# Per-parity completion semaphores for the prefetched context and residual loads in a software-pipelined mLSTM cross-attention and FFN kernel

A Trainium2 kernel in raw Bass, reviewed for correctness before it was run.

## The reference

~~~python
import numpy as np
import jax
import jax.numpy as jnp
def _softmax(x, axis=-1):
    return jax.nn.softmax(x, axis=axis)
def _gelu(x):
    return jax.nn.gelu(x, approximate=True)
def _silu(x):
    return jax.nn.silu(x)
def _sigmoid(x):
    return jax.nn.sigmoid(x)
def _layernorm(x, axis=-1, eps=1e-05):
    m = jnp.mean(x, axis=axis, keepdims=True)
    v = jnp.var(x, axis=axis, keepdims=True)
    return (x - m) / jnp.sqrt(v + eps)
def _scatter_add(tgt, idx, src, axis=0):
    return tgt.at[idx].add(src)
def _segment_sum(src, seg, n):
    return jax.ops.segment_sum(src, seg, n)
kernel_name = 'mk_xattn_ffn_d1_seqx_r4_3c2c3c'
def setup_inputs(seed: int=0):
    np.random.seed(seed)
    _w = jnp.asarray
    def _rec_inputs():
        import jax
        import jax.numpy as jnp
        _rk = jax.random.key(seed)
        x = -0.0002928 + 1 * jax.random.normal(jax.random.fold_in(_rk, 1), (16, 256, 256), jnp.float32)
        _lenS = 256 - jax.random.randint(jax.random.fold_in(_rk, 7), (16,), 0, max(1, 256 // 4) + 1, jnp.int32)
        _lenS2 = 256 - jax.random.randint(jax.random.fold_in(_rk, 8), (16,), 0, max(1, 256 // 4) + 1, jnp.int32)
        _ctx_1024P = jax.random.normal(jax.random.fold_in(_rk, 11), (16, 16, 256), jnp.float32)
        _ctx_1024c = jax.random.dirichlet(jax.random.fold_in(_rk, 511), 0.3 * jnp.ones((16,), jnp.float32), (16, 256))
        _ctx_1024t = jnp.einsum('bsk,bkd->bsd', _ctx_1024c, _ctx_1024P)
        _ctx_1024t = _ctx_1024t * jax.lax.rsqrt(jnp.mean(jnp.square(_ctx_1024t)) + 1e-12) * 0.953939
        ctx_1024 = -1.39393e-06 + 0.999914 * (_ctx_1024t + 0.3 * jax.random.normal(jax.random.fold_in(_rk, 611), (16, 256, 256), jnp.float32))
        return (x, ctx_1024)
    x, ctx_1024 = _rec_inputs()
    def _L0_xattn_setup():
        import jax, jax.numpy as jnp
        import numpy as np
        B, S, DIM, NH = (2, 512, 256, 8)
        DH = DIM // NH
        GATE_SOFT_CAP = 15.0
        BACKEND_EPS = 5e-05
        NORM_EPS = 1e-06
        def _mlstm_parallel(q, k, v, i_pre, f_pre):
            log_fg = jax.nn.log_sigmoid(f_pre)
            lf_cs = jnp.cumsum(log_fg, axis=-1)
            lf = jnp.concatenate([jnp.zeros_like(lf_cs[..., :1]), lf_cs], axis=-1)
            log_d = lf[..., 1:, None] - lf[..., None, 1:] + i_pre[..., None, :]
            t_idx = jnp.arange(q.shape[2])
            mask = t_idx[:, None] >= t_idx[None, :]
            log_d = jnp.where(mask, log_d, -jnp.inf)
            m = jnp.max(log_d, axis=-1, keepdims=True)
            d_mat = jnp.exp(log_d - m)
            scores = jnp.einsum('bhtd,bhsd->bhts', q, k) * (1.0 / np.sqrt(DH))
            s_mat = scores * d_mat
            denom = jnp.maximum(jnp.abs(jnp.sum(s_mat, axis=-1, keepdims=True)), jnp.exp(-m)) + BACKEND_EPS
            return jnp.einsum('bhts,bhsd->bhtd', s_mat, v) / denom
        key = jax.random.key(seed)
        kq, kk, kv, kw = jax.random.split(key, 4)
        q = jax.random.normal(kq, (B, S, DIM), dtype=jnp.float32)
        k = jax.random.normal(kk, (B, S, DIM), dtype=jnp.float32)
        v = jax.random.normal(kv, (B, S, DIM), dtype=jnp.float32)
        ifgate_w = 0.02 * jax.random.normal(kw, (2 * NH, 3 * DIM), dtype=jnp.float32)
        ifgate_b = jnp.concatenate([jnp.full((NH,), -10.0, dtype=jnp.float32), jnp.linspace(3.0, 6.0, NH, dtype=jnp.float32)])
        outnorm_w = jnp.zeros((DIM,), dtype=jnp.float32)
        return {'q': q, 'k': k, 'v': v, 'ifgate_w': ifgate_w, 'ifgate_b': ifgate_b, 'outnorm_w': outnorm_w}
    _L0_xattn_all = _L0_xattn_setup()
    _L0_xattn_in = {k: v for k, v in _L0_xattn_all.items() if k in ('ifgate_w', 'ifgate_b', 'outnorm_w')}
    del _L0_xattn_all
    def _L0_ffn_setup():
        import jax, jax.numpy as jnp
        import numpy as np
        D_IN, D_HID = (256, 1024)
        def _ternary(key, shape):
            return jax.random.randint(key, shape, -1, 2).astype(jnp.float32)
        def _tlin(x, w, s):
            return jnp.einsum('bsi,oi->bso', x, w) * s
        key = jax.random.key(seed)
        ks = jax.random.split(key, 12)
        inv = lambda fan: 1.0 / np.sqrt(fan).astype(np.float32)
        return {'x': jax.random.normal(ks[0], (4, 512, D_IN), dtype=jnp.float32), 'w1_w': _ternary(ks[1], (D_HID, D_IN)), 'w1_s': jax.random.uniform(ks[2], (D_HID,), dtype=jnp.float32) * inv(D_IN), 'w2_w': _ternary(ks[3], (D_HID, D_IN)), 'w2_s': jax.random.uniform(ks[4], (D_HID,), dtype=jnp.float32) * inv(D_IN), 'h1_w': _ternary(ks[5], (D_HID, D_HID)), 'h1_s': jax.random.uniform(ks[6], (D_HID,), dtype=jnp.float32) * inv(D_HID), 'h2_w': _ternary(ks[7], (D_HID, D_HID)), 'h2_s': jax.random.uniform(ks[8], (D_HID,), dtype=jnp.float32) * inv(D_HID), 'w3_w': _ternary(ks[9], (D_IN, D_HID)), 'w3_s': jax.random.uniform(ks[10], (D_IN,), dtype=jnp.float32) * inv(D_HID)}
    _L0_ffn_all = _L0_ffn_setup()
    _L0_ffn_in = {k: v for k, v in _L0_ffn_all.items() if k in ('w1_w', 'w1_s', 'w2_w', 'w2_s', 'h1_w', 'h1_s', 'h2_w', 'h2_s', 'w3_w', 'w3_s')}
    del _L0_ffn_all
    return {'x': x, 'ctx_1024': ctx_1024, 'L0_xattn_ifgate_w': _L0_xattn_in['ifgate_w'], 'L0_xattn_ifgate_b': _L0_xattn_in['ifgate_b'], 'L0_xattn_outnorm_w': _L0_xattn_in['outnorm_w'], 'L0_ffn_w1_w': _L0_ffn_in['w1_w'], 'L0_ffn_w1_s': _L0_ffn_in['w1_s'], 'L0_ffn_w2_w': _L0_ffn_in['w2_w'], 'L0_ffn_w2_s': _L0_ffn_in['w2_s'], 'L0_ffn_h1_w': _L0_ffn_in['h1_w'], 'L0_ffn_h1_s': _L0_ffn_in['h1_s'], 'L0_ffn_h2_w': _L0_ffn_in['h2_w'], 'L0_ffn_h2_s': _L0_ffn_in['h2_s'], 'L0_ffn_w3_w': _L0_ffn_in['w3_w'], 'L0_ffn_w3_s': _L0_ffn_in['w3_s']}
def reference(x, ctx_1024, L0_xattn_ifgate_w, L0_xattn_ifgate_b, L0_xattn_outnorm_w, L0_ffn_w1_w, L0_ffn_w1_s, L0_ffn_w2_w, L0_ffn_w2_s, L0_ffn_h1_w, L0_ffn_h1_s, L0_ffn_h2_w, L0_ffn_h2_s, L0_ffn_w3_w, L0_ffn_w3_s):
    import jax
    import jax.numpy as jnp
    def _L0_xattn_ref(q, k, v, ifgate_w, ifgate_b, outnorm_w):
        import jax, jax.numpy as jnp
        import numpy as np
        B, S, DIM, NH = (2, 512, 256, 8)
        DH = DIM // NH
        GATE_SOFT_CAP = 15.0
        BACKEND_EPS = 5e-05
        NORM_EPS = 1e-06
        def _mlstm_parallel(q, k, v, i_pre, f_pre):
            log_fg = jax.nn.log_sigmoid(f_pre)
            lf_cs = jnp.cumsum(log_fg, axis=-1)
            lf = jnp.concatenate([jnp.zeros_like(lf_cs[..., :1]), lf_cs], axis=-1)
            log_d = lf[..., 1:, None] - lf[..., None, 1:] + i_pre[..., None, :]
            t_idx = jnp.arange(q.shape[2])
            mask = t_idx[:, None] >= t_idx[None, :]
            log_d = jnp.where(mask, log_d, -jnp.inf)
            m = jnp.max(log_d, axis=-1, keepdims=True)
            d_mat = jnp.exp(log_d - m)
            scores = jnp.einsum('bhtd,bhsd->bhts', q, k) * (1.0 / np.sqrt(DH))
            s_mat = scores * d_mat
            denom = jnp.maximum(jnp.abs(jnp.sum(s_mat, axis=-1, keepdims=True)), jnp.exp(-m)) + BACKEND_EPS
            return jnp.einsum('bhts,bhsd->bhtd', s_mat, v) / denom
        b, s, dim = q.shape
        gate_in = jnp.concatenate([q, k, v], axis=-1)
        pre = gate_in @ ifgate_w.T + ifgate_b
        pre = GATE_SOFT_CAP * jnp.tanh(pre / GATE_SOFT_CAP)
        i_pre = pre[..., :NH].transpose(0, 2, 1)
        f_pre = pre[..., NH:].transpose(0, 2, 1)
        qh = q.reshape(b, s, NH, DH).transpose(0, 2, 1, 3)
        kh = k.reshape(b, s, NH, DH).transpose(0, 2, 1, 3)
        vh = v.reshape(b, s, NH, DH).transpose(0, 2, 1, 3)
        h = _mlstm_parallel(qh, kh, vh, i_pre, f_pre)
        rrms = jax.lax.rsqrt(jnp.mean(h * h, axis=-1, keepdims=True) + NORM_EPS)
        gain = (1.0 + outnorm_w).reshape(1, NH, 1, DH)
        h = h * rrms * gain
        return h.transpose(0, 2, 1, 3).reshape(b, s, dim)
    def _L0_ffn_ref(x, w1_w, w1_s, w2_w, w2_s, h1_w, h1_s, h2_w, h2_s, w3_w, w3_s):
        import jax, jax.numpy as jnp
        import numpy as np
        D_IN, D_HID = (256, 1024)
        def _ternary(key, shape):
            return jax.random.randint(key, shape, -1, 2).astype(jnp.float32)
        def _tlin(x, w, s):
            return jnp.einsum('bsi,oi->bso', x, w) * s
        h = jax.nn.silu(_tlin(x, w1_w, w1_s)) * _tlin(x, w2_w, w2_s)
        h = jax.nn.gelu(_tlin(h, h1_w, h1_s), approximate=False)
        h = jax.nn.gelu(_tlin(h, h2_w, h2_s), approximate=False)
        return _tlin(h, w3_w, w3_s)
    x = x + _L0_xattn_ref(_layernorm(x, axis=-1), ctx_1024, ctx_1024, L0_xattn_ifgate_w, L0_xattn_ifgate_b, L0_xattn_outnorm_w)
    x = x + _L0_ffn_ref(_layernorm(x, axis=-1), L0_ffn_w1_w, L0_ffn_w1_s, L0_ffn_w2_w, L0_ffn_w2_s, L0_ffn_h1_w, L0_ffn_h1_s, L0_ffn_h2_w, L0_ffn_h2_s, L0_ffn_w3_w, L0_ffn_w3_s)
    return x
_drawn_inputs = setup_inputs
def setup_inputs(seed=0):
    import zlib
    import numpy as np
    out = dict(_drawn_inputs(seed))
    spreads = {'L0_xattn_outnorm_w': (0.0, 0.1)}
    factors = {}
    for name, (base, spread) in spreads.items():
        noise = np.random.default_rng([zlib.crc32(name.encode()), seed]).standard_normal(out[name].shape)
        drawn = base * np.exp(spread * noise) if base else spread * noise
        out[name] = jnp.asarray(drawn.astype(out[name].dtype))
    for name, factor in factors.items():
        out[name] = (out[name] * factor).astype(out[name].dtype)
    return out
~~~

## The kernel before

This version failed with a semaphore race:

~~~text
SemaphoreRace: SP (I-59) increments semaphore 127:s_ctxT from 16 to 32 and is not ordered after Activation (I-516)'s wait for it >= 16, which can be met by SP (I-54) (incremented it to 16) and also by this update: on hardware the wait may pass after either.
~~~

Parts that the change does not touch are left out, as marked.

~~~python
from contextlib import ExitStack
import numpy as np
import concourse.bass as bass
from concourse import mybir
ALU = mybir.AluOpType
ACT = mybir.ActivationFunctionType
AX = mybir.AxisListType
F32 = mybir.dt.float32
F32R = mybir.dt.float32r
BF16 = mybir.dt.bfloat16
I32 = mybir.dt.int32
P = 128
BATCH, SEQ, DIM = 16, 256, 256
HEADS, DH = 8, 32
HID = 1024
TILES = SEQ // P
CH = DIM // P
KH = HID // P
ROWGRP = P // DH
DV = DH + 1
CAP = 15.0
SCORE_SCALE = float(1.0 / np.sqrt(DH))
BACKEND_EPS, RMS_EPS, LN_EPS = 5e-05, 1e-06, 1e-05
MASKED = 1e30
RSQRT_SEED = 0x5F3759DF
W = 2
PAIRS = BATCH // W
NT = W * SEQ
Q = W * TILES
BH = W * HEADS
UNIT = 1024
# ... lines 32 to 36 left out
UNITS = UNIT_W3 + KH * DIM // UNIT
COLS = UNITS * UNIT
LOADS = ((0, 2), (0, 2), (1, 2), (1, 2), (1, 1), (1, 3), (2, 4), (2, 4), (3, 2))
LAYERS = 4
GELU = 4
STAGE = 4
ROW_G, ROW_FLOOR, ROW_CHUNK = 0, 32, 64
ROWS = ROW_CHUNK + BH
GATE_COLS = ROW_FLOOR + BH
ROW_LOW = 64
SPLIT_COLS = ROW_LOW + GATE_COLS
SPLIT_WIDTH = SPLIT_COLS + HEADS
RSQRT_STEPS = 11
NORM_STEPS = 3 + RSQRT_STEPS
MIX_STEPS = 8 + RSQRT_STEPS + 1
GATE_STEPS = 3
SCAN_STEPS = 6
RESIDUAL_STEPS = 3
MASK_STEPS = W * CH
EXP_STEPS = W * CH
SMAT_STEPS = W * ROWGRP
def build(nc, x, ctx_tok, ctx_t, gate_w, gate_b, outnorm_w, w_cols, scales, w3_s, out):
    with ExitStack() as stack:
        def sb(name, shape, dt=F32):
            return stack.enter_context(nc.sbuf_tensor(name, shape, dt))
        def sem(name):
            return stack.enter_context(nc.semaphore(name))
        x1_kept = nc.dram_tensor("x1_kept", [PAIRS, P, Q, DIM], F32, kind="Internal").ap()
        m_rows = nc.dram_tensor("m_rows", [BH, SEQ], F32, kind="Internal").ap()
# ... lines 66 to 68 left out
        z2_hi, z2_lo = h_hi[1][:, 0:CH], h_lo[1][:, 0:CH]
        keys_hi, keys_lo = h_hi[0][:, 4:4 + CH], h_lo[0][:, 4:4 + CH]
        normed_hi, normed_lo = h_hi[0][:, 6:6 + CH], h_lo[0][:, 6:6 + CH]
        decay = sb("decay", [P, BH * SEQ])
        stage = decay
        h_sq = decay[:, 0:Q * DIM]
        gw_in = decay[:, 0:3 * CH * 2 * HEADS].rearrange("p (c g) -> p c g", g=2 * HEADS)
        gw = decay[:, 128:128 + 2 * CH * 2 * HEADS].rearrange("p (c g) -> p c g", g=2 * HEADS)
        work = sb("work", [P, GELU, NT])
        xs = [sb(f"xs{n}", [P, Q, DIM]) for n in range(2)]
        z = sb("z", [P, Q, DIM])
        zT_buf = sb("zT", [P, CH, NT])
        ctxT_buf = sb("ctxT", [P, CH, NT])
        v_aug = sb("v_aug", [P, Q, HEADS, DV])
        rows = sb("rows", [ROWS, SEQ])
        state = sb("state", [P, W * HEADS * DV])
        num = sb("num", [P, Q * HEADS * DV])
        cols = sb("cols", [P, TILES, ROWS])
        e_cols = sb("e_cols", [P, TILES, 2, BH])
        floor = sb("floor", [P, W, TILES, HEADS])
        k_wt = num[:, 0:W * HEADS * DH].rearrange("p (b h d) -> p b h d", b=W, d=DH)
        heads = num[:].rearrange("p (n e) -> p n e", e=DV)
        z2 = num[:, 0:Q * DIM].rearrange("p (q d) -> p q d", q=Q)
        y_tmp = num[:, 0:Q * DIM].rearrange("p (b n) -> p b n", b=W)
        w3s_b = sb("w3s_b", [P, DIM])
        gain_b = sb("gain_b", [P, DIM])
        ident = sb("ident", [P, P])
        future = sb("future", [P, P])
        head_mask = sb("head_mask", [P, CH, ROWGRP, DV])
        gw_split = sb("gw_split", [P, 2 * CH, SPLIT_WIDTH], F32R)
        scl = sb("scl", [P, 4, KH])
        gb_in = sb("gb_in", [GATE_COLS, 1])
        gb = sb("gb", [GATE_COLS, 1])
        stats = sb("stats", [P, Q, 6])
        mv = sb("mv", [P, Q, 2])
        nw = sb("nw", [P, 4, Q])
        rms = sb("rms", [P, 4, Q * HEADS])
        den = sb("den", [P, 2, Q * HEADS])
        inexact = sb("inexact", [P, UNITS])
        inexact_sum = sb("inexact_sum", [P, 1])
        general = sb("general", [1, 1], I32)
        ones = sb("ones", [P, 1])
        ps_f = stack.enter_context(nc.psum_tensor("ps_f", [P, 4, NT], F32))
        ps_a = stack.enter_context(nc.psum_tensor("ps_a", [P, 4, NT], F32))
        s_alone = sem("s_alone")
        s_gb0 = sem("s_gb0")
        s_cleared = sem("s_cleared")
        s_const = sem("s_const")
        s_layer_const = sem("s_layer_const")
        s_gain = sem("s_gain")
        s_gw = sem("s_gw")
        s_gw_split = sem("s_gw_split")
        s_gb = sem("s_gb")
        s_ident = sem("s_ident")
        s_wgt = [sem(f"s_wgt{n}") for n in range(LAYERS)]
        s_raw = [sem(f"s_raw{n}") for n in range(2)]
        s_inexact = sem("s_inexact")
        s_inexact_sum = sem("s_inexact_sum")
        s_inexact_all = sem("s_inexact_all")
        s_general = sem("s_general")
        s_unit = [sem(f"s_unit{n}") for n in range(STAGE)]
        s_x1in = sem("s_x1in")
        s_zin = sem("s_zin")
        s_xin = sem("s_xin")
        s_ctxT = sem("s_ctxT")
        s_v = sem("s_v")
        s_norm1 = sem("s_norm1")
        s_z = sem("s_z")
        s_zT = sem("s_zT")
        s_zTe = sem("s_zTe")
        s_keys_hi = sem("s_keys_hi")
        s_keys_lo = sem("s_keys_lo")
        s_zhi = sem("s_zhi")
        s_zlo = sem("s_zlo")
        s_gate = sem("s_gate")
        s_gate_low = sem("s_gate_low")
        s_gate_sum = sem("s_gate_sum")
        s_gact = sem("s_gact")
        s_scan = sem("s_scan")
        s_mst = sem("s_mst")
        s_mall = [sem(f"s_mall{n}") for n in range(W)]
        s_colT = sem("s_colT")
        s_cols = sem("s_cols")
        s_ecols = sem("s_ecols")
        s_floor = sem("s_floor")
        s_mask = sem("s_mask")
        s_exp = sem("s_exp")
        s_qk = sem("s_qk")
        s_smat = sem("s_smat")
        s_kwt = sem("s_kwt")
        s_st = sem("s_st")
        s_state = sem("s_state")
        s_pv = sem("s_pv")
        s_farmm = sem("s_farmm")
        s_far = sem("s_far")
        s_near = sem("s_near")
        s_num = sem("s_num")
        s_mix = sem("s_mix")
        s_resid = sem("s_resid")
        s_x1kept = sem("s_x1kept")
        s_norm2 = sem("s_norm2")
        s_z2 = sem("s_z2")
        s_z2T = sem("s_z2T")
        s_z2hi = sem("s_z2hi")
        s_z2lo = sem("s_z2lo")
        s_ab = sem("s_ab")
        s_silu = sem("s_silu")
        s_hf = sem("s_hf")
        s_hi1 = sem("s_hi1")
        s_lo1 = sem("s_lo1")
        s_mm = sem("s_mm")
        s_gelu = sem("s_gelu")
        s_hi = sem("s_hi")
        s_lo = sem("s_lo")
        s_ymm = sem("s_ymm")
        s_ysc = sem("s_ysc")
        s_y = sem("s_y")
        s_out = sem("s_out")
        def first(j):
            return isinstance(j, int) and j == 0
        def early(j):
            return isinstance(j, int) and j == 1
        def zT(j):
            return work[:, 0:CH] if first(j) else zT_buf[:]
        def ctxT(j):
            return work[:, CH:2 * CH] if first(j) else ctxT_buf[:]
        def spare(j, n):
            return xs[1][:].rearrange("p q d -> p (q d)")[:, n * SEQ:(n + 1) * SEQ]
        def gate_low(j):
            return spare(j, 0)[0:GATE_COLS] if early(j) else decay[0:GATE_COLS, Q * DIM:Q * DIM + SEQ]
        def gate_sum(j):
            return spare(j, 1)[0:GATE_COLS] if early(j) else decay[0:GATE_COLS, Q * DIM + SEQ:Q * DIM + 2 * SEQ]
        def f_row(j):
            return spare(j, 2)[0:BH] if early(j) else state[0:BH, 0:SEQ]
        def m_row(j):
            return spare(j, 3)[0:BH] if early(j) else state[0:BH, SEQ:2 * SEQ]
        def gate_bank(j, n):
            return ps_f[:, n] if early(j) else ps_a[:, n]
        def resident(i):
            return xs[i % 2] if isinstance(i, int) else xs[0]
        def turn_of(i):
            return 2 * i % 4 if isinstance(i, int) else 0
        def reuse(eng, semaphore, value):
            if not (isinstance(value, int) and value <= 0):
                eng.wait_ge(semaphore, value)
        def score_tiles(b):
            return decay[:, b * HEADS * SEQ:(b + 1) * HEADS * SEQ].rearrange("p (c r n) -> p c r n", c=CH, r=ROWGRP)
        def decay_of(b, h, t):
            at = ((b * HEADS + h) * TILES + t) * P
            return decay[:, at:at + P]
        ORDER = [u for n in range(N_W1) for u in (UNIT_W1 + n, UNIT_W2 + n)] + list(range(UNIT_H1, UNITS))
        PER_SLOT = [len(range(n, UNITS, STAGE)) for n in range(STAGE)]
        def weights_in(eng, layer):
            eng.wait_ge(s_wgt[layer], 16 * sum(n == layer for n, _ in LOADS))
        def unit_landed(i, u):
            q = ORDER.index(u)
            return s_unit[q % STAGE], 16 * (PER_SLOT[q % STAGE] * i + q // STAGE + 1)
        def if_general(eng, path):
            eng.wait_ge(s_general, 1)
            with eng.If(eng.value_load(general[0:1, 0:1]) != 0):
                with eng.Fori(0, PAIRS) as i:
                    path(i)
        block = stack.enter_context(nc.Block())
        def raw(n):
            return decay[:, n % 2 * 3 * UNIT // 2:n % 2 * 3 * UNIT // 2 + UNIT]
        def marks(n):
            return decay[:, n % 2 * 3 * UNIT // 2 + UNIT:(n % 2 + 1) * 3 * UNIT // 2].bitcast(BF16)
        @block.sync
        def _(sp):
            def load_z(j):
                reuse(sp, s_zT, j)
                sp.dma_start(z[:], x[j]).then_inc(s_zin, 16)
            def load_ctxT(j):
                reuse(sp, s_qk, W * (j - 1) if j > 1 else 0)
                sp.dma_start(ctxT(j), ctx_t[j]).then_inc(s_ctxT, 16)
            def load_v(j):
                reuse(sp, s_pv, Q * j)
                reuse(sp, s_kwt, j)
                sp.dma_start(v_aug[:], ctx_tok[j]).then_inc(s_v, 16)
            def load_x(j):
                if early(j):
                    sp.wait_ge(s_scan, SCAN_STEPS * 2)
                    sp.wait_ge(s_mst, 16 * 2)
                reuse(sp, s_out, 16 * (j - 1))
                sp.dma_start(xs[j % 2][:], x[j]).then_inc(s_xin, 16)
            def keep_rows(j):
                sp.wait_ge(s_scan, SCAN_STEPS * j + 3)
                for b in range(W):
                    reuse(sp, s_mall[b], 16 * j)
                sp.dma_start(m_rows, m_row(j)).then_inc(s_mst, 16)
            def spread_max(j):
                sp.wait_ge(s_mst, 16 * j + 16)
                reuse(sp, s_pv, Q * j)
                for b in range(W):
                    part = slice(b * HEADS, (b + 1) * HEADS)
                    sp.dma_start(decay[:, b * HEADS * SEQ:(b + 1) * HEADS * SEQ].rearrange("p (h t) -> p h t", h=HEADS),
                                 m_rows[part].rearrange("(o h) t -> o h t", o=1).to_broadcast([P, HEADS, SEQ]))\
                      .then_inc(s_mall[b], 16)
            def keep_x1(j):
                sp.wait_ge(s_resid, RESIDUAL_STEPS * (j + 1))
                sp.dma_start(x1_kept[j], xs[j % 2][:]).then_inc(s_x1kept, 16)
            def store(i):
                sp.wait_ge(s_y, W * (i + 1))
                sp.dma_start(out[i], xs[i % 2][:]).then_inc(s_out, 16)
            def load_raw(n):
                if n < 2:
                    sp.wait_ge(s_mix, MIX_STEPS * PAIRS)
                else:
                    sp.wait_ge(s_inexact, n - 1)
                sp.dma_start(raw(n), w_cols[:, n * UNIT:(n + 1) * UNIT]).then_inc(s_raw[n % 2], 16)
            load_z(0)
            sp.dma_start(gw_in, gate_w).then_inc(s_gw, 16)
            load_ctxT(0)
            sp.wait_ge(s_gb0, 1)
            sp.dma_start(gb_in[:], gate_b).then_inc(s_const, 16)
            load_z(1)
            load_ctxT(1)
            load_v(0)
            load_x(0)
            sp.dma_start(gain_b[:], outnorm_w.to_broadcast([P, DIM])).then_inc(s_gain, 16)
            sp.dma_start(scl[:], scales).then_inc(s_layer_const, 16)
            sp.dma_start(w3s_b[:], w3_s.to_broadcast([P, DIM])).then_inc(s_layer_const, 16)
            keep_rows(0)
            spread_max(0)
            keep_rows(1)
            spread_max(1)
            load_v(1)
            load_x(1)
            keep_x1(0)
            for i in range(PAIRS):
                j, g = i + 1, i + 2
                if j < PAIRS and j > 1:
                    load_x(j)
                if g < PAIRS:
                    load_z(g)
                    load_ctxT(g)
                    load_v(g)
                if j < PAIRS:
                    keep_x1(j)
                if g < PAIRS:
                    keep_rows(g)
                    spread_max(g)
                if i == PAIRS - 1:
                    for n in range(UNITS):
                        load_raw(n)
                store(i)
            sp.wait_ge(s_x1kept, 16 * PAIRS)
            sp.wait_ge(s_out, 16 * PAIRS)
            def general_path(i):
                g = PAIRS + i
                sp.wait_ge(s_out, 16 * g)
                sp.sem_inc(s_alone, 1)
                sp.dma_start(xs[0][:], x1_kept[bass.ds(i, 1)].rearrange("b p q d -> (b p) q d")).then_inc(s_x1in, 16)
                for q, u in enumerate(ORDER):
                    if q < STAGE:
# ... lines 324 to 332 left out
                sp.sem_inc(s_alone, 1)
                sp.dma_start(out[bass.ds(i, 1)].rearrange("b p q d -> (b p) q d"), xs[0][:]).then_inc(s_out, 16)
                sp.wait_ge(s_out, 16 * g + 16)
                sp.sem_inc(s_alone, 1)
            if_general(sp, general_path)
        @block.gpsimd
        def _(pool):
            pool.memset(gb_in[:], 0.0).then_inc(s_gb0, 1)
            def load_weights(loads):
                for n in loads:
                    layer, units = LOADS[n]
                    start = sum(u for _, u in LOADS[:n]) * UNIT
                    part = slice(start, start + units * UNIT)
                    pool.dma_start(wgt[:, part], w_cols[:, part]).then_inc(s_wgt[layer], 16)
            def weigh_keys(j):
                pool.wait_ge(s_ecols, j + 1)
                pool.wait_ge(s_v, 16 * j + 16)
                reuse(pool, s_z2T, j)
                for b in range(W):
                    w = e_cols[:, 0, 1, b * HEADS:(b + 1) * HEADS].rearrange("p (h o) -> p h o", o=1).to_broadcast([P, HEADS, DH])
                    last = pool.tensor_tensor(k_wt[:, b], v_aug[:, b * TILES, :, 0:DH], w, ALU.mult)
                last.then_inc(s_kwt, 1)
            def split_keys_low(j):
                pool.wait_ge(s_keys_hi, j + 1)
                pool.tensor_tensor(keys_lo, ctxT(j), keys_hi.bitcast(F32), ALU.subtract).then_inc(s_keys_lo, 1)
            def split_normed_low(j):
                pool.wait_ge(s_zhi, j + 1)
                pool.tensor_tensor(normed_lo, zT(j), normed_hi.bitcast(F32), ALU.subtract).then_inc(s_zlo, 1)
            pool.memset(ident[:], 0.0).then_inc(s_ident, 1)
            pool.memset(head_mask[:], SCORE_SCALE).then_inc(s_ident, 1)
            pool.memset(future[:], 0.0).then_inc(s_ident, 1)
            pool.memset(ones[:], 1.0).then_inc(s_ident, 1)
            pool.wait_ge(s_ident, 4)
            pool.affine_select(out=ident[:], in_=ident[:], compare_op=ALU.not_equal, fill=1.0, base=0,
                               pattern=[[-1, P]], channel_multiplier=1).then_inc(s_ident, 1)
            load_weights((0, 1))
            pool.affine_select(out=future[:], in_=future[:], compare_op=ALU.is_ge, fill=MASKED, base=0,
                               pattern=[[1, P]], channel_multiplier=-1).then_inc(s_ident, 1)
            pool.affine_select(out=head_mask[:], in_=head_mask[:], compare_op=ALU.is_ge, fill=0.0, base=0,
                               pattern=[[0, CH], [-DH, ROWGRP], [0, DV]], channel_multiplier=1).then_inc(s_ident, 1)
            pool.wait_ge(s_ident, 7)
            pool.affine_select(out=head_mask[:], in_=head_mask[:], compare_op=ALU.is_ge, fill=0.0, base=DH - 1,
                               pattern=[[0, CH], [DH, ROWGRP], [0, DV]], channel_multiplier=-1).then_inc(s_ident, 1)
            split_keys_low(0)
            split_normed_low(0)
            load_weights((2, 3))
            split_keys_low(1)
            split_normed_low(1)
            load_weights((4, 5))
            weigh_keys(0)
            load_weights((6, 7, 8))
            for i in range(PAIRS):
                j, g = i + 1, i + 2
                if j < PAIRS:
                    weigh_keys(j)
                if g < PAIRS:
                    split_keys_low(g)
                    split_normed_low(g)
            def general_path(i):
                pool.sem_inc(s_alone, 1)
            if_general(pool, general_path)
        @block.scalar
        def _(act):
            def split_keys(j):
                act.wait_ge(s_ctxT, 16 * j + 16)
                reuse(act, s_gate, j)
                if j >= 2:
                    act.wait_ge(s_mm, 2 * KH * (j - 2) + KH)
                act.activation(keys_hi, ctxT(j), ACT.Copy).then_inc(s_keys_hi, 1)
            def take_zT(j):
                act.wait_ge(s_zT, j + 1)
                source = ps_f[:, 0:CH] if early(j) else ps_a[:, 0:CH]
                act.activation(zT(j), source, ACT.Copy).then_inc(s_zTe, 1)
                reuse(act, s_gate, j)
                if j >= 2:
                    act.wait_ge(s_mm, 2 * KH * (j - 2) + KH)
                act.activation(normed_hi, source, ACT.Copy).then_inc(s_zhi, 1)
            def take_gate_low(j):
                act.wait_ge(s_gate, j + 1)
                act.activation(gate_low(j), gate_bank(j, 2)[ROW_LOW:SPLIT_COLS, 0:SEQ], ACT.Copy).then_inc(s_gate_low, 1)
            def soft_cap(j):
                act.wait_ge(s_gate_sum, j + 1)
                act.activation(rows[0:GATE_COLS], gate_sum(j), ACT.Tanh, bias=gb[:], scale=1.0 / CAP).then_inc(s_gact, 1)
            def softplus(j):
                act.preload_act_table_set("natural_log_exp_and_others")
                act.wait_ge(s_gact, GATE_STEPS * j + 1)
                if j >= 2:
                    act.wait_ge(s_num, j)
                act.activation(f_row(j), rows[ROW_FLOOR:GATE_COLS], ACT.Exp, scale=-CAP).then_inc(s_gact, 1)
                act.wait_ge(s_gact, GATE_STEPS * j + 2)
                act.activation(f_row(j), f_row(j), ACT.Ln, bias=1.0).then_inc(s_gact, 1)
            def take_cols(j):
                act.wait_ge(s_colT, j + 1)
                reuse(act, s_mask, MASK_STEPS * j)
                act.activation(cols[:].rearrange("p t r -> p (t r)"), gate_bank(j, 2)[:, SEQ:SEQ + TILES * ROWS], ACT.Copy)\
                   .then_inc(s_cols, 1)
            def decay_cols(j):
                act.wait_ge(s_cols, j + 1)
                reuse(act, s_num, j)
                for k, r0 in enumerate((ROW_FLOOR, ROW_CHUNK)):
                    last = act.activation(e_cols[:, :, k, :], cols[:, :, r0:r0 + BH], ACT.Exp)
                last.then_inc(s_ecols, 1)
            def decays(j):
                for n in range(EXP_STEPS):
                    act.wait_ge(s_mask, MASK_STEPS * j + n + 1)
                    part = decay[:, n * ROWGRP * SEQ:(n + 1) * ROWGRP * SEQ]
                    act.activation(part, part, ACT.Exp, scale=-1.0).then_inc(s_exp, 1)
            def take_near(j):
                act.wait_ge(s_pv, Q * j + W)
                dst = num[:].rearrange("p (b t e) -> p b t e", b=W, t=TILES)[:, :, 0]
                act.activation(dst, ps_a[:, 2:4, 0:HEADS * DV], ACT.Copy).then_inc(s_near, 1)
            def take_z2T(j):
                act.wait_ge(s_z2T, j + 1)
                act.activation(z2_hi, ps_a[:, 0:CH], ACT.Copy).then_inc(s_z2hi, 1)
            def silu(i, m):
                bank = (turn_of(i) + 2 * m) % 4
                act.wait_ge(s_ab, KH * i + m + 1)
                act.activation(work[:, m % 2], ps_f[:, bank], ACT.Silu, scale=scl[:, 0, m:m + 1]).then_inc(s_silu, 1)
            def hi_1(i, m):
                act.wait_ge(s_hf, KH * i + m + 1)
                act.activation(h_hi[0][:, m], work[:, 2 + m % 2], ACT.Copy).then_inc(s_hi1, 1)
            def gelu(i, layer, m):
                n = 2 * KH * i + KH * layer + m
                act.wait_ge(s_mm, n + 1)
                if layer == 0 and m < GELU:
                    act.wait_ge(s_lo1, KH * i + KH)
                else:
                    act.wait_ge(s_lo, n - GELU + 1)
# ... lines 461 to 520 left out
        def _(dve):
# ... lines 522 to 618 left out
                    last = dve.tensor_scalar(floor[:, b], e[:, b], BACKEND_EPS, None, ALU.add)
                last.then_inc(s_floor, 1)
            def weigh_scores(j, b):
                for r in range(ROWGRP):
                    dve.wait_ge(s_qk, W * j + b + 1)
                    dve.wait_ge(s_exp, EXP_STEPS * j + CH * (b + 1))
                    s = score_tiles(b)[:, :, r]
                    dve.scalar_tensor_tensor(s, ps_a[:, r].rearrange("p (c n) -> p c n", c=CH), SCORE_SCALE, s, ALU.mult, ALU.mult)\
                       .then_inc(s_smat, 1)
            def take_state(j):
                dve.wait_ge(s_st, j + 1)
                mask = head_mask[:].rearrange("p c h d -> p (c h d)").rearrange("p (o n) -> p o n", o=1)\
                    .to_broadcast([P, W, HEADS * DV])
                dve.tensor_tensor(state[:].rearrange("p (b n) -> p b n", b=W), ps_a[:, 0:W, 0:HEADS * DV], mask, ALU.mult)\
                   .then_inc(s_state, 1)
            def take_far(j):
                dve.wait_ge(s_farmm, j + 1)
                far = state[:].rearrange("p (b h d) -> p b h d", b=W, d=DV)
                u = e_cols[:, 1, 1, :].rearrange("p (b h o) -> p b h o", b=W, o=1).to_broadcast([P, W, HEADS, DV])
                dve.tensor_tensor(far, ps_a[:, 0:W, 0:HEADS * DV].rearrange("p b (h d) -> p b h d", d=DV), u, ALU.mult)\
                   .then_inc(s_far, 1)
            def take_num(j):
                dve.wait_ge(s_far, j + 1)
                dve.wait_ge(s_pv, Q * j + Q)
                dst = num[:].rearrange("p (b t e) -> p b t e", b=W, t=TILES)[:, :, 1]
                dve.tensor_tensor(dst, ps_a[:, 2:4, 0:HEADS * DV], state[:].rearrange("p (b n) -> p b n", b=W), ALU.add)\
                   .then_inc(s_num, 1)
            def mix_divide(j):
                count[s_mix] = 0
                base = MIX_STEPS * j
                total = heads[:, :, DH]
                dve.wait_ge(s_near, j + 1)
                dve.wait_ge(s_num, j + 1)
                dve.wait_ge(s_floor, j + 1)
                link(s_mix, base, dve.scalar_tensor_tensor(den[:, 0], total, -1.0, total, ALU.mult, ALU.max))
                link(s_mix, base, dve.scalar_tensor_tensor(den[:, 0], den[:, 0], BACKEND_EPS,
                                                           floor[:].rearrange("p b t h -> p (b t h)"), ALU.add, ALU.max))
                link(s_mix, base, dve.reciprocal(den[:, 1], den[:, 0]))
            def mix_square(j):
                base = MIX_STEPS * j
                sq = h_sq.rearrange("p (n d) -> p n d", d=DH)
                link(s_mix, base, dve.tensor_tensor(sq, heads[:, :, 0:DH], heads[:, :, 0:DH], ALU.mult))
                link(s_mix, base, dve.tensor_reduce(rms[:, 2], sq, AX.X, ALU.add))
                link(s_mix, base, dve.tensor_tensor(rms[:, 2], rms[:, 2], den[:, 1], ALU.mult))
                link(s_mix, base, dve.scalar_tensor_tensor(rms[:, 2], rms[:, 2], 1.0 / DH, den[:, 1], ALU.mult, ALU.mult))
                link(s_mix, base, dve.tensor_scalar(rms[:, 0], rms[:, 2], RMS_EPS, None, ALU.add))
            def mix_rsqrt(j):
                base = MIX_STEPS * j
                rsqrt(s_mix, base, rms, Q * HEADS)
                link(s_mix, base, dve.tensor_tensor(den[:, 0], rms[:, 3], den[:, 1], ALU.mult))
                assert count[s_mix] == MIX_STEPS
            def residual(j):
                n = RESIDUAL_STEPS * j
                h = heads[:, :, 0:DH]
                per_head = den[:, 0].rearrange("p (h o) -> p h o", o=1).to_broadcast([P, Q * HEADS, DH])
                dve.tensor_tensor(h, h, per_head, ALU.mult).then_inc(s_resid, 1)
                dve.wait_ge(s_resid, n + 1)
                if j == 0:
                    dve.wait_ge(s_gain, 17)
                split = h.rearrange("p (q h) d -> p q h d", q=Q)
                gain = gain_b[:].rearrange("p (o h d) -> p o h d", o=1, d=DH).to_broadcast([P, Q, HEADS, DH])
                dve.tensor_tensor(split, split, gain, ALU.mult).then_inc(s_resid, 1)
                dve.wait_ge(s_resid, n + 2)
                dve.wait_ge(s_xin, 16 * j + 16)
                kept = xs[j % 2][:].rearrange("p q (h d) -> p (q h) d", d=DH)
                dve.tensor_tensor(kept, h, kept, ALU.add).then_inc(s_resid, 1)
                dve.wait_ge(s_resid, n + 3)
            def take_z2T(j):
                dve.wait_ge(s_z2hi, j + 1)
                dve.tensor_tensor(z2_lo, ps_a[:, 0:CH], z2_hi.bitcast(F32), ALU.subtract).then_inc(s_z2lo, 1)
            def swiglu(i, m):
                n = KH * i + m
                bank = (turn_of(i) + 2 * m + 1) % 4
                dve.wait_ge(s_silu, n + 1)
                if m >= 2:
                    dve.wait_ge(s_lo1, n - 1)
                dve.scalar_tensor_tensor(work[:, 2 + m % 2], ps_f[:, bank], scl[:, 1, m:m + 1], work[:, m % 2],
                                         ALU.mult, ALU.mult).then_inc(s_hf, 1)
            def lo_1(i, m):
                dve.wait_ge(s_hi1, KH * i + m + 1)
                dve.tensor_tensor(h_lo[0][:, m], work[:, 2 + m % 2], h_hi[0][:, m].bitcast(F32), ALU.subtract).then_inc(s_lo1, 1)
            def lo(i, layer, m):
                dve.wait_ge(s_hi, 2 * KH * i + KH * layer + m + 1)
                dve.tensor_tensor(h_lo[1 - layer][:, m], work[:, m % GELU], h_hi[1 - layer][:, m].bitcast(F32),
                                  ALU.subtract).then_inc(s_lo, 1)
            def finish(i):
                kept = resident(i)[:].rearrange("p (b t) d -> p b (t d)", b=W)
                scale = w3s_b[:].rearrange("p (o d) -> p o d", o=1).to_broadcast([P, TILES, DIM])
                for b in range(W):
                    dve.wait_ge(s_ymm, Q * i + W * TILES - W + b + 1)
                    bank = (turn_of(i) + b) % 4
                    dve.tensor_tensor(y_tmp[:, b].rearrange("p (t d) -> p t d", t=TILES),
                                      ps_f[:, bank].rearrange("p (t d) -> p t d", t=TILES), scale, ALU.mult).then_inc(s_ysc, 1)
                if isinstance(i, int):
                    dve.wait_ge(s_x1kept, 16 * i + 16)
                for b in range(W):
                    dve.wait_ge(s_ysc, W * i + b + 1)
                    dve.tensor_tensor(kept[:, b], y_tmp[:, b], kept[:, b], ALU.add).then_inc(s_y, 1)
            def compare(n):
                if n == 0:
                    for layer in range(LAYERS):
                        weights_in(dve, layer)
                dve.wait_ge(s_raw[n % 2], 16 * (n // 2) + 16)
                dve.scalar_tensor_tensor(marks(n), raw(n), 1.0, wgt[:, n * UNIT:(n + 1) * UNIT].bitcast(F32),
                                         ALU.mult, ALU.not_equal, accum_out=inexact[:, n:n + 1]).then_inc(s_inexact, 1)
            def decide():
                dve.wait_ge(s_inexact, UNITS)
                dve.tensor_reduce(inexact_sum[:], inexact[:], AX.X, ALU.add).then_inc(s_inexact_sum, 1)
                dve.wait_ge(s_inexact_all, 1)
                dve.tensor_scalar(general[:], ps_a[0:1, 0, 0:1], 0.0, None, ALU.is_gt).then_inc(s_general, 1)
            def batch(i, a_stage, g_stage, last=False):
                j, g = i + 1, i + 2
                for m in range(KH):
                    swiglu(i, m)
                    if m >= 1:
                        lo_1(i, m - 1)
                lo_1(i, KH - 1)
                if a_stage:
                    masks(j)
                    floors(j)
                    weigh_scores(j, 0)
                for m in range(KH):
                    lo(i, 0, m)
                    if a_stage and m == 1:
                        weigh_scores(j, 1)
                    if g_stage and m == 3:
                        norm_1_stats(g)
# ... lines 746 to 757 left out
                if a_stage:
                    mix_square(j)
                    mix_rsqrt(j)
                    residual(j)
                    norm_2_stats(j, xs[j % 2])
                for m in range(KH):
                    lo(i, 1, m)
                    if a_stage and m == 1:
                        norm_rsqrt(s_norm2, j)
                        norm_2_apply(j, xs[j % 2])
                    if g_stage and m == 2:
                        add_gate_low(g)
# ... lines 770 to 810 left out
            residual(0)
            norm_2_stats(0, xs[0])
            norm_rsqrt(s_norm2, 0)
            norm_2_apply(0, xs[0])
            take_z2T(0)
            dve.wait_ge(s_layer_const, 32)
            for i in range(PAIRS):
                batch(i, i + 1 < PAIRS, i + 2 < PAIRS, last=i == PAIRS - 1)
            def general_path(i):
                g = PAIRS + i
                dve.wait_ge(s_x1in, 16 * i + 16)
                norm_2_stats(g, xs[0])
                norm_rsqrt(s_norm2, g)
                norm_2_apply(g, xs[0])
                take_z2T(g)
                batch(g, False, False)
            if_general(dve, general_path)
        @block.tensor
        def _(pe):
# ... lines 830 to 871 left out
            def scores(j, b):
# ... lines 873 to 879 left out
                for t in range(TILES):
                    for c in range(CH):
                        for r in range(ROWGRP):
                            d = slice(r * DH, (r + 1) * DH)
                            col = (c * TILES + t) * P
                            at = slice((b * TILES + t) * P, (b * TILES + t + 1) * P)
                            last = pe.matmul(ps_a[:, r, col:col + P], ctxT(j)[d, c, at], zT(j)[d, c, at], start=True, stop=True)
                last.then_inc(s_qk, 1)
            def make_state(j):
# ... lines 889 to 1054 left out
def kernel(x, ctx_1024, L0_xattn_ifgate_w, L0_xattn_ifgate_b, L0_xattn_outnorm_w, L0_ffn_w1_w, L0_ffn_w1_s, L0_ffn_w2_w,
# ... lines 1056 to 1062 left out
    v_aug[..., 0:DH] = tok(ctx).reshape(PAIRS, P, Q, HEADS, DH)
    ctx_t = np.ascontiguousarray(ctx.reshape(PAIRS, NT, CH, P).transpose(0, 3, 2, 1))
    def up(w):
        return np.asarray(w).reshape(N_W1, KH // N_W1, P, CH, P).transpose(0, 4, 1, 3, 2).reshape(N_W1, P, UNIT)
# ... lines 1067 to 1081 left out
    arrays = {
        "x": tok(x), "ctx_tok": v_aug, "ctx_t": ctx_t, "gate_w": gate_w, "gate_b": gate_b,
        "outnorm_w": np.ascontiguousarray(np.asarray(L0_xattn_outnorm_w).reshape(1, DIM)),
        "w_cols": w_cols, "scales": scales, "w3_s": np.ascontiguousarray(np.asarray(L0_ffn_w3_s).reshape(1, DIM)),
    }
    nc = bacc.Bacc("TRN2", target_bir_lowering=False, num_devices=1, dynamic_dma_scratch_size=8192)
    args = {n: nc.dram_tensor(n, a.shape, F32, kind="ExternalInput").ap() for n, a in arrays.items()}
    out = nc.dram_tensor("out", (PAIRS, P, Q, DIM), F32, kind="ExternalOutput").ap()
# ... lines 1090 to 1093 left out
~~~

## The change

Two streams of loads run ahead of their consumers: the transposed context through `load_ctxT` and the residual input through `load_x`. Each stream now has two semaphores, chosen by the parity of the pair, so that loads of neighbouring pairs no longer count on the same semaphore. The consumers `split_keys` and `residual` wait on the semaphore of their own parity at `16 * (j // 2) + 16`. Buffers, schedule and arithmetic stay as they were.

~~~diff
--- before.py
+++ after.py
@@ -128,10 +128,10 @@
         s_general = sem("s_general")
         s_unit = [sem(f"s_unit{n}") for n in range(STAGE)]
         s_x1in = sem("s_x1in")
         s_zin = sem("s_zin")
-        s_xin = sem("s_xin")
-        s_ctxT = sem("s_ctxT")
+        s_xin = [sem(f"s_xin{n}") for n in range(2)]
+        s_ctxT = [sem(f"s_ctxT{n}") for n in range(2)]
         s_v = sem("s_v")
         s_norm1 = sem("s_norm1")
         s_z = sem("s_z")
         s_zT = sem("s_zT")
@@ -239,9 +239,9 @@
                 reuse(sp, s_zT, j)
                 sp.dma_start(z[:], x[j]).then_inc(s_zin, 16)
             def load_ctxT(j):
                 reuse(sp, s_qk, W * (j - 1) if j > 1 else 0)
-                sp.dma_start(ctxT(j), ctx_t[j]).then_inc(s_ctxT, 16)
+                sp.dma_start(ctxT(j), ctx_t[j]).then_inc(s_ctxT[j % 2], 16)
             def load_v(j):
                 reuse(sp, s_pv, Q * j)
                 reuse(sp, s_kwt, j)
                 sp.dma_start(v_aug[:], ctx_tok[j]).then_inc(s_v, 16)
@@ -249,9 +249,9 @@
                 if early(j):
                     sp.wait_ge(s_scan, SCAN_STEPS * 2)
                     sp.wait_ge(s_mst, 16 * 2)
                 reuse(sp, s_out, 16 * (j - 1))
-                sp.dma_start(xs[j % 2][:], x[j]).then_inc(s_xin, 16)
+                sp.dma_start(xs[j % 2][:], x[j]).then_inc(s_xin[j % 2], 16)
             def keep_rows(j):
                 sp.wait_ge(s_scan, SCAN_STEPS * j + 3)
                 for b in range(W):
                     reuse(sp, s_mall[b], 16 * j)
@@ -393,9 +393,9 @@
             if_general(pool, general_path)
         @block.scalar
         def _(act):
             def split_keys(j):
-                act.wait_ge(s_ctxT, 16 * j + 16)
+                act.wait_ge(s_ctxT[j % 2], 16 * (j // 2) + 16)
                 reuse(act, s_gate, j)
                 if j >= 2:
                     act.wait_ge(s_mm, 2 * KH * (j - 2) + KH)
                 act.activation(keys_hi, ctxT(j), ACT.Copy).then_inc(s_keys_hi, 1)
@@ -678,9 +678,9 @@
                 split = h.rearrange("p (q h) d -> p q h d", q=Q)
                 gain = gain_b[:].rearrange("p (o h d) -> p o h d", o=1, d=DH).to_broadcast([P, Q, HEADS, DH])
                 dve.tensor_tensor(split, split, gain, ALU.mult).then_inc(s_resid, 1)
                 dve.wait_ge(s_resid, n + 2)
-                dve.wait_ge(s_xin, 16 * j + 16)
+                dve.wait_ge(s_xin[j % 2], 16 * (j // 2) + 16)
                 kept = xs[j % 2][:].rearrange("p q (h d) -> p (q h) d", d=DH)
                 dve.tensor_tensor(kept, h, kept, ALU.add).then_inc(s_resid, 1)
                 dve.wait_ge(s_resid, n + 3)
             def take_z2T(j):
~~~

## The check

The check is the build for the chip, then a run in the instruction-level simulator with its race detector on. The run must end, and the outputs must be finite and agree with the reference within bounds. The ways it can end:

A. it passes
B. a data race: two accesses to the same memory (SBUF, PSUM or DRAM) that nothing orders, a PSUM bank conflict among them
C. a semaphore race: a wait that different increments can meet, or an increment or clear that is not ordered with a wait and can change what the wait sees
D. deadlock or hang: instructions wait on each other for ever, whether the build finds the cycle, the simulator stops, or the run times out
E. NaN or inf turns up in an output or on the way
F. wrong values: finite, but they differ from the reference by more than the check allows
G. a read of memory that was never written or still holds another tile's data, or an access out of bounds
H. the build refuses the kernel: no space, an operand or instruction that the hardware rules do not allow, or a check of the builder such as low-precision accumulation
I. the chip stops the program with an error

## The review, before the run

**The changed counts.**
- `s_ctxT[0]` receives pairs 0, 2, 4, 6 and `s_ctxT[1]` receives pairs 1, 3, 5, 7. The wait `16 * (j // 2) + 16` gives 16, 16, 32, 32 and so on, which matches.
- Load 1 can no longer satisfy the wait of `split_keys(0)`, so the reported race is gone.
- Load 2 raises `s_ctxT[0]` from 16 to 32. SP has by then waited for `s_resid >= 3` (`keep_x1(0)`), which lies downstream of pair 0's gates and so of `split_keys(0)`. Load 3 follows `s_qk >= 4` and is ordered the same way.
- `s_xin`: `load_x(2)` waits for `s_out >= 16`, which follows `residual(0)`. Safe.
- All visible uses pass Python integers and index the lists. A leftover use in the omitted lines would break the build, which is unlikely.

**Other load semaphores.**
- `s_zin`: `load_z(j)` waits for `s_zT >= j`, downstream of the previous z wait. Safe.
- `s_v`: `load_v(j)` waits for both `s_pv` and `s_kwt`, so both readers are done. Safe.
- `s_mst`: SP waits for it itself before the next `keep_rows`. Safe.
- `s_mall[b]`: `spread_max(j)` waits for `s_pv >= Q*j`, downstream of the masks' wait. Safe.
- `s_raw` alternates by parity behind `s_inexact >= n - 1`. Safe.

**ctxT_buf, the least trusted place.** `ctxT(j)` returns `work[:, CH:2 * CH]` for pair 0 and `ctxT_buf[:]` for every later pair. Pairs 1 and 2 therefore share one buffer.

The last readers of pair 1 are the PE matmuls in `scores(1, 0)` and `scores(1, 1)`, which use `ctxT(j)[d, c, at]`. Each `scores` call adds one to `s_qk`, and `weigh_scores` confirms the count with `W * j + b + 1`. Pair 0 ends at 2, pair 1 at 4 and pair 2 at 6.

The overwrite is guarded by `reuse(sp, s_qk, W * (j - 1) if j > 1 else 0)`. For `j = 2` that is `s_qk >= 2`, which proves only that pair 0's scores are finished. Pair 0 did not even use this buffer. The single buffer needs `W * j = 4`; the existing value would suit two alternating buffers.

No other SP wait closes the gap. Before `load_ctxT(2)`, SP has waited for `s_pv >= 4`, `s_kwt >= 1`, `s_scan >= 12`, `s_resid >= 3` and `s_zT >= 2`. None of these follows pair 1's scores.

Those scores come later. DVE runs `take_z2T(0)`, which reads `ps_a[:, 0:CH]`, before `batch(0)`. `weigh_scores(1, 0)` inside `batch(0)` reads all four `ps_a` banks, so `scores(1, 0)` must follow the z2 transposes, hence `residual(0)`. SP can issue the DMA as soon as `residual(0)` ends, so pair 2's context can land before or while PE reads pair 1's. Pair 3 repeats this with `s_qk >= 4` against a needed 6.

The semaphore split does not touch this ordering. On values alone it would also corrupt the scores, but a race detector should stop first.

**Further suspicions.**
- `s_x1kept` is one semaphore for all pairs. `keep_x1(1)` needs only `s_resid >= 6`, which `residual(1)` reaches in the middle of `batch(0)`. `finish(0)` waits for `s_x1kept >= 16` only after the second hidden layer. The 16-to-32 DMA increment is not ordered after that wait. This resembles the reported race, but comes later in the run than pair 1's first scores.
- `spread_max(1)` overwrites `decay` after `s_pv >= 4`, while `mix_square(0)` uses `h_sq = decay[:, 0:Q * DIM]`. Safety depends on whether the omitted prologue puts pair 1's scan after `mix_square(0)`.

**Numerics and deadlock.** The arithmetic is unchanged. The guard is too weak rather than too strong, so it adds no cycle.

Chances: A 8%, B 66%, C 16%, D 2%, E 1%, F 3%, G 1%, H 3%, I 0%.

Forecast: B

## The result

The version failed with a data race.

~~~text
RaceCondition: Single-core race (core 0)
WRITE(decay) without proper synchronization with prior op WRITE(decay) that updates s_mall0 to 32, but this WRITE only waited on s_mall0 >= 16. The prior op is SDMA packets on HWDGE queue of SP (qSPDynamicHW) engines 0,1,2,3,4,5,6,7,8,9,10,11,12,13,14,15 (#15 on engine 0).
Prior Instruction I-76 :  SP DMACopy wait:S[s_pv]>=4 out=[dt.float32@decay_set:[[4096, 128], [1, 2048]]] in=[dt.float32@m_rows_set:[[0, 128], [1, 2048]]] queue=qSPDynamicHW mode=Copy oob_is_err=True cce_op=AluOpType.bypass single_packet=False ant_dge_precooked=True  update:S[s_mall0]+=16
Current Instruction I-2098 : DVE TensorTensor wait:S[s_mix]>=3 out=[dt.float32@decay_set:[[4096, 128], [1, 1024]]] in=[dt.float32@num_set:[[1056, 128], [33, 32], [1, 32]], dt.float32@num_set:[[1056, 128], [33, 32], [1, 32]]] op=AluOpType.mult  update:S[s_mix]++1
~~~

## The repair

A later version passed the same check. Against the failing version:

~~~diff
--- before.py
+++ after.py
@@ -233,19 +233,19 @@
             return decay[:, n % 2 * 3 * UNIT // 2:n % 2 * 3 * UNIT // 2 + UNIT]
         def marks(n):
             return decay[:, n % 2 * 3 * UNIT // 2 + UNIT:(n % 2 + 1) * 3 * UNIT // 2].bitcast(BF16)
         @block.sync
         def _(sp):
             def load_z(j):
                 reuse(sp, s_zT, j)
                 sp.dma_start(z[:], x[j]).then_inc(s_zin, 16)
             def load_ctxT(j):
-                reuse(sp, s_qk, W * (j - 1) if j > 1 else 0)
+                reuse(sp, s_qk, W * j if j > 1 else 0)
                 sp.dma_start(ctxT(j), ctx_t[j]).then_inc(s_ctxT[j % 2], 16)
             def load_v(j):
                 reuse(sp, s_pv, Q * j)
                 reuse(sp, s_kwt, j)
                 sp.dma_start(v_aug[:], ctx_tok[j]).then_inc(s_v, 16)
             def load_x(j):
                 if early(j):
                     sp.wait_ge(s_scan, SCAN_STEPS * 2)
                     sp.wait_ge(s_mst, 16 * 2)
@@ -253,18 +253,20 @@
                 sp.dma_start(xs[j % 2][:], x[j]).then_inc(s_xin[j % 2], 16)
             def keep_rows(j):
                 sp.wait_ge(s_scan, SCAN_STEPS * j + 3)
                 for b in range(W):
                     reuse(sp, s_mall[b], 16 * j)
                 sp.dma_start(m_rows, m_row(j)).then_inc(s_mst, 16)
             def spread_max(j):
                 sp.wait_ge(s_mst, 16 * j + 16)
                 reuse(sp, s_pv, Q * j)
+                if j:
+                    sp.wait_ge(s_mix, MIX_STEPS * (j - 1) + 5)
                 for b in range(W):
                     part = slice(b * HEADS, (b + 1) * HEADS)
                     sp.dma_start(decay[:, b * HEADS * SEQ:(b + 1) * HEADS * SEQ].rearrange("p (h t) -> p h t", h=HEADS),
                                  m_rows[part].rearrange("(o h) t -> o h t", o=1).to_broadcast([P, HEADS, SEQ]))\
                       .then_inc(s_mall[b], 16)
             def keep_x1(j):
                 sp.wait_ge(s_resid, RESIDUAL_STEPS * (j + 1))
                 sp.dma_start(x1_kept[j], xs[j % 2][:]).then_inc(s_x1kept, 16)
             def store(i):
~~~

## Which parts matter

Each of these was run through the same check:

- only the part of the repair at lines 242 to 242 (from `reuse(sp, s_qk, W * (j - 1) if j > 1 else 0)`) of the failing version: failed with a data race, as before
- only the part of the repair at lines 262 to 262 (from `for b in range(W):`) of the failing version: failed with a data race ("RaceCondition: Single-core race (core 0) / READ(ctxT) without proper synchronization with prior op WRITE(ctxT) that updates s_ctxT0 to 32, but this READ only waited on s_ctxT0 >= 16. The prior op is SDMA packets on HWDGE queue of SP (qSPDynamicHW) engines 0,1,2,3,4,5,6,7,8,9,10,11,12,13,14,15 (#21 on engine 0). / Prior Instruction I-90 :  SP DMACopy wait:S[s_qk]>=2 out=[dt.float32@ctxT_set:[[1024, 128], [1, 1024]]] in=[dt.float32@ctx_t_set+262144:[[1024, 128], [1, 1024]]] queue=qSPDynamicHW mode=Copy oob_is_err=True cce_op=AluOpType.bypass single_packet=")

## Why

**The two accesses.** The current instruction is a DVE multiply of two `num` views into the first 1024 columns of `decay`, with the wait `S[s_mix]>=3`. That is the first step of `mix_square(0)`. `mix_divide(0)` makes three linked steps, and `h_sq = decay[:, 0:Q * DIM]` is 4 × 256 = 1024 columns.

The prior instruction is an SP DMA from `m_rows` into 2048 columns of `decay`, with the wait `S[s_pv]>=4`, raising `s_mall0` to 32. That is the `b = 0` half of `spread_max(1)`. `reuse(sp, s_pv, Q * j)` gives 4 at `j = 1`, and the second increment of `s_mall[0]` gives 32. The two writes share columns 0 to 1023.

**Why nothing orders them.** `spread_max(1)` waits for `s_mst >= 32` and `s_pv >= 4`. The `s_pv` wait proves that pair 0's value matmuls are done, so its score tiles in `decay` are dead. It does not cover the second use of the buffer: `mix_square(0)` reuses it as scratch, after `take_num(0)` has waited for the same count, `dve.wait_ge(s_pv, Q * j + Q)`. The same count therefore stands before both writers and does not order one behind the other.

The `s_mst` wait leads back to pair 1's scan, and the tool finds no order through it. DVE has seen only `s_mall0 >= 16`, which is pair 0's spread.

Two of the possible orders do damage. If the DMA lands before the square, the squares overwrite pair 1's maxima. If it lands between the square and the reduce, pair 0's sums of squares are wrong.

**Why only at pair 1.** In the loop, SP calls `keep_x1(j)` before `spread_max(g)`, with g = j + 1. Its wait on `s_resid` lies after the whole mix of pair j. In the prologue `spread_max(1)` comes before `keep_x1(0)`.

The semaphore split does not touch these lines. The fault was already in the earlier version, which stopped first on the `s_ctxT` race.

**The repair.** `sp.wait_ge(s_mix, MIX_STEPS * (j - 1) + 5)` cures this race. At `j = 1` it asks for 5: three divide steps, the square, and the `tensor_reduce` that is the last reader of `h_sq`. It orders the DMA behind both the write and the read. For later pairs the `s_resid` wait already implies it.

The other line, `reuse(sp, s_qk, W * j if j > 1 else 0)`, cures a second, separate race. Pairs 1 and 2 share `ctxT_buf`, and `W * (j - 1)` at `j = 2` asked for 2, which is only pair 0's scores. `W * j` asks for 4, which includes pair 1's.

The runs of parts decide this. With only the `s_qk` line, the check fails as before. With only the `s_mix` line, it reports a READ of `ctxT` against a DMA that waited `S[s_qk]>=2` and raises `s_ctxT0` to 32, which is pair 2's load. Its source offset is 262144 = 2 × 128 × 1024. Neither line alone passes.

**Not settled.** The message of that second run is cut off before its reading instruction. Where the prologue places pair 1's scan on DVE is in lines left out above.

## On a chip

It would be a real hazard on a chip: the Trainium skill's "Trainium Architecture — The Big Picture" says that engines run in parallel and synchronise only through semaphores, and no semaphore lies between this DMA and the DVE scratch use. Harm would be wrong maxima for pair 1 or wrong norms for pair 0, without an error. No run above shows how often the timing would hit it.

## The review in hindsight

The letter was right, but the place named as cause was not the one that stopped the check. The `ctxT_buf` analysis was correct: the run with only the `s_mix` line reports a race on that buffer with pair 2's load as the writer, though its reader is cut off. It is hit later, because `load_ctxT(2)` follows `keep_x1(0)` on SP and so comes after `mix_square(0)`.

The real first fault appeared under further suspicions and was left open: "Safety depends on whether the omitted prologue puts pair 1's scan after `mix_square(0)`." That prologue is left out above, so full proof was not available.

Visible lines did point one way. `gate_low` and `gate_sum` avoid `decay` for `early(j)`, and `f_row` and `m_row` avoid `state`, so pair 1's gates and scan appear built to run while pair 0 still uses those buffers. `spread_max(1)` also stands before `keep_x1(0)` in SP's order, and no visible SP wait names `s_mix` before that point. Ranking the suspicions by time would have put this one first.

The `s_x1kept` suspicion did not come true: the passing version leaves it as it was.

## What to carry to other kernels

When a buffer has several lives under different names, the guard on the next overwrite must cover every earlier life, the last one and scratch views included. Here a count for the value matmuls stood before both the refill and the scratch writer. Check the prologue's order separately from the loop's, because a wait that protects every loop trip may come too late there. In a guard such as `W * (j - 1)`, ask how many buffers alternate: with one, the previous trip's readers must be counted. After one race is removed, expect others that the earlier stop had hidden.
